# A change to a kernel

A Trainium2 kernel in raw Bass for eight cores. Each change is traced through the code before it is run; then its result is given, and at the end why.

## The inputs

From the reference program:

~~~python
kernel_name = 'mk_conv_preact_d1_conv_nchw128_cfd58e'
_drawn_inputs = setup_inputs
def setup_inputs(seed: int = 0):
    np.random.seed(seed)
    _w = jnp.asarray
    def _rec_inputs():
        import jax
        import jax.numpy as jnp
        _gk = jax.random.key(seed)
        x = -0.0003929 + 0.9999 * jax.random.normal(jax.random.fold_in(_gk, 1), (2, 128, 256, 256), jnp.float32)
        return x
    x = _rec_inputs()
    def _L0_conv_setup():
        import jax, jax.numpy as jnp
        import numpy as np
        BS = 4
        NH = 8
        DH = 32
        DIN = 128
        DOUT = 128
        H = 256
        W = 256
        B = 2
        key = jax.random.key(seed)
        k1, k2, k3 = jax.random.split(key, 3)
        x = jax.random.normal(k1, (B, DIN, H, W), jnp.float32)
        w_in = jax.random.normal(k2, (3 * NH * DH, DIN), jnp.float32) * 0.05
        b_in = jnp.full((3 * NH * DH,), 0.01, jnp.float32)
        w_out = jax.random.normal(k3, (DOUT, NH * DH), jnp.float32) * 0.05
        b_out = jnp.full((DOUT,), 0.01, jnp.float32)
        d = jnp.abs(jnp.arange(4 * BS, dtype=jnp.float32) - 2 * BS) ** 2.0
        vals = 1.0 / 16.0 * (d[:, None] + d[None, :]).reshape(-1)
        pce = jnp.tile(vals[None, :], (NH, 1)).astype(jnp.float32)
        return {'x': x, 'w_in': w_in, 'b_in': b_in, 'w_out': w_out, 'b_out': b_out, 'pce': pce}
    _L0_conv_all = _L0_conv_setup()
    _L0_conv_in = {k: v for k, v in _L0_conv_all.items() if k in ('w_in', 'b_in', 'w_out', 'b_out', 'pce', )}
    del _L0_conv_all
    return {
        "x": x,
        "L0_conv_w_in": _L0_conv_in["w_in"],
        "L0_conv_b_in": _L0_conv_in["b_in"],
        "L0_conv_w_out": _L0_conv_in["w_out"],
        "L0_conv_b_out": _L0_conv_in["b_out"],
        "L0_conv_pce": _L0_conv_in["pce"],
    }
def setup_inputs(seed=0):
    import zlib
    import numpy as np
    out = dict(_drawn_inputs(seed))
    spreads = {'L0_conv_b_in': (0.009999999776482582, 0.2), 'L0_conv_b_out': (0.009999999776482582, 0.2)}
    factors = {}
    for name, (base, spread) in spreads.items():
        noise = np.random.default_rng([zlib.crc32(name.encode()), seed]).standard_normal(out[name].shape)
        drawn = base * np.exp(spread * noise) if base else spread * noise
        out[name] = jnp.asarray(drawn.astype(out[name].dtype))
    for name, factor in factors.items():
        out[name] = (out[name] * factor).astype(out[name].dtype)
    return out
~~~

## The kernel

This version passes the check below.

~~~python
from contextlib import ExitStack
import concourse.bass as bass
from concourse import mybir
from concourse.alu_op_type import AluOpType as ALU
BATCH, CH, HEIGHT, WIDTH = 2, 128, 256, 256
HEADS, HEAD_DIM, BLOCK = 8, 32, 4
GROUP_CH = 4
EPS = 1e-5
SCALE = HEAD_DIM ** -0.5
PARTS = 128
HG = 2
HPG = HEADS // HG
HD = HEADS * HEAD_DIM
QB = BLOCK * BLOCK
WIN = 3 * BLOCK
WIN_KEYS = WIN * WIN
GROUP_Q = HPG * QB
STRIP = 2 * BLOCK
KROWS = STRIP + 2 * BLOCK
SPAN = 4 * BLOCK
QUADS = WIDTH // SPAN
PAIRS = QUADS // 2
PAIR_TOKENS = 2 * STRIP * SPAN
PAIR_BLOCKS = 2 * SPAN // BLOCK
KCOLS = WIDTH + 2 * BLOCK
WB = WIN // BLOCK
KB = KROWS // BLOCK
KCB = KCOLS // BLOCK
TILE_CB = PARTS // (KB * QB)
TILES = KCB // TILE_CB
PIECE = 2 * SPAN
PIECES = WIDTH // PIECE
PIECE_TOKENS = PIECE * STRIP
PIECE_CB = PIECE // BLOCK
BAND_B = STRIP // BLOCK
CB_KEYS = BAND_B * QB
PLAIN_ROWS, BLOCKED_ROWS = 0, 1
BLOCKED = 1.0e30
BIG = 3.0e38
CORES = 8
CORES_PER_IMAGE = CORES // BATCH
OWN_ROWS = HEIGHT // CORES_PER_IMAGE
STRIPS = OWN_ROWS // STRIP
BANDS = STRIPS + 1
ALL_PIECES = BANDS * PIECES
ALL_QUADS = STRIPS * QUADS
STAT_ROWS = 4
STAT_BUFS = 8
STAT_LOADS = HEIGHT // STAT_ROWS
STAT_PIECE = 512
STAT_PIECES = STAT_ROWS * WIDTH // STAT_PIECE
STAT_PARTS = (0, 3 * STAT_LOADS // 4, STAT_LOADS)
PT_OWN, PT_SHARED = 10, 6
WARM_UP, STAY_WARM = 40, 12
AHEAD = 3
LANES = 4
LOADED_EARLY = 4
EARLY = 2
def build(nc, x_image, x, x_own, w_in_t, b_in_c, w_out_t, b_out_c, pce, ident_d, group_avg_d, head_mask_d, edge_d, out):
    f32 = mybir.dt.float32
    f32r = mybir.dt.float32r
    ACT = mybir.ActivationFunctionType
    ctx = ExitStack()
    with ctx:
        def sb(name, shape, dtype=f32):
            return ctx.enter_context(nc.sbuf_tensor(name, shape, dtype))
        def pb(name):
            return ctx.enter_context(nc.psum_tensor(name, [PARTS, 512], f32))
        def sem(name):
            return ctx.enter_context(nc.semaphore(name))
        w_parts = sb("w_parts", [PARTS, 2, 3 * HD], f32r)
        w_out_parts = sb("w_out_parts", [PARTS, 2, HG, CH], f32r)
        b_in = sb("b_in", [PARTS, 3 * HG])
        b_out = sb("b_out", [PARTS, 1])
        ident = sb("ident", [PARTS, PARTS])
        group_avg = sb("group_avg", [PARTS, 2, PARTS])
        head_mask = sb("head_mask", [PARTS, 2])
        edge_block = sb("edge_block", [PARTS, 2])
        moments = sb("moments", [PARTS, 2, 2])
        var_eps = sb("var_eps", [PARTS, 1])
        minus_half = sb("minus_half", [PARTS, 1])
        norm = sb("norm", [PARTS, 3])
        b_all = sb("b_all", [PARTS, 3 * HG])
        bias_raw = sb("bias_raw", [PARTS, 2, WIN, WIN])
        bias_all = sb("bias_all", [PARTS, 2, 2, 3, WB, WB, QB])
        x_band = sb("x_band", [PARTS, 2, PIECES, PIECE_TOKENS])
        y_strip = sb("y_strip", [PARTS, 2, PAIRS, PAIR_TOKENS])
        xh_parts = sb("xh_parts", [PARTS, 2, 2, PIECE_TOKENS], f32r)
        k_all = sb("k_all", [PARTS, HG, KCB, KB, QB])
        q_all = sb("q_all", [PARTS, 2, HG, BAND_B, WIDTH // BLOCK, QB])
        v_stage = sb("v_stage", [PARTS, 2, 2, HD])
        v_all = sb("v_all", [PARTS, TILES, HD])
        raw_weights = v_stage[:].rearrange("p s h c -> p (s h c)")
        w_in = raw_weights[:, 0:3 * HD]
        w_out = raw_weights[:, 3 * HD:3 * HD + HG * CH].rearrange("p (g c) -> p g c", g=HG)
        stat_in = k_all[:].rearrange("p g c b k -> p (g c b k)")[:, 0:STAT_BUFS * STAT_ROWS * WIDTH].rearrange(
            "p (b n) -> p b n", b=STAT_BUFS)
        q_diag = sb("q_diag", [PARTS, 2, HG, 2, 4, 2 * QB])
        stats = q_diag[:].rearrange("p j g r i q -> p (j g r i q)")[:, 0:STAT_LOADS * STAT_PIECES * 6].rearrange(
            "p (a s) -> p a s", s=6)
        probs = sb("probs", [PARTS, 2, 2, 2, 2 * WB, KB, QB])
        minus_max = sb("minus_max", [PARTS, 2, 8])
        row_sum = sb("row_sum", [PARTS, 2, 8])
        inv_sum = sb("inv_sum", [PARTS, 2, 8])
        pt_sb = sb("pt_sb", [PARTS, 2 * PT_OWN + PT_SHARED, 2, HEADS, QB])
        o_parts = sb("o_parts", [PARTS, 2, HG, PAIR_TOKENS], f32r)
        kq_bank, v_bank, o_bank, y_bank = pb("kq_bank"), pb("v_bank"), pb("o_bank"), pb("y_bank")
        s_bank = [pb("s_bank0"), pb("s_bank1")]
        t_bank, th_bank = pb("t_bank"), pb("th_bank")
        loaded_const, bias_in, bias_swapped = sem("loaded_const"), sem("bias_in"), sem("bias_swapped")
        stat_loaded = [sem(f"stat_loaded{n}") for n in range(STAT_BUFS)]
        stat_read = sem("stat_read")
        dve_step, pool_step, tables_ready = sem("dve_step"), sem("pool_step"), sem("tables_ready")
        avg_in, avg_out, var_ready, rstd_ready = sem("avg_in"), sem("avg_out"), sem("var_ready"), sem("rstd_ready")
        mean_ready, mean_seen, bias_ready = sem("mean_ready"), sem("mean_seen"), sem("bias_ready")
        out_bias_made, out_bias_ready = sem("out_bias_made"), sem("out_bias_ready")
        cleared_pool = sem("cleared_pool")
        x_loaded = [sem(f"x_loaded{b}") for b in range(2)]
        x_piece, y_loaded, y_stored = (
            [sem(f"{name}{lane}") for lane in range(LANES)] for name in ("x_piece", "y_loaded", "y_stored"))
        xh_rounded, xh_split = sem("xh_rounded"), sem("xh_split")
        k_made, k_shifted, k_ready = sem("k_made"), sem("k_shifted"), sem("k_ready")
        q_made, q_biased, q_ready = sem("q_made"), sem("q_biased"), sem("q_ready")
        v_made, v_ready, v_shifted = sem("v_made"), sem("v_ready"), sem("v_shifted")
        v_placed = [sem("v_placed_even"), sem("v_placed_odd")]
        s_made, biased, exp_done, inverted, normed = (
            sem("s_made"), sem("biased"), sem("exp_done"), sem("inverted"), sem("normed"))
        t_made, pt_act, pt_dve = sem("t_made"), sem("pt_act"), sem("pt_dve")
        o_made, o_ready, o_split, y_made, y_ready = sem("o_made"), sem("o_ready"), sem("o_split"), sem("y_made"), sem("y_ready")
        N_CONST = 8
        N_BIAS = QB
        HALF_TILES = PIECE_CB // TILE_CB // 2
        V_MOVES = PIECE_CB // 2
        HALF = PARTS // TILE_CB
        PT_FULL, PT_LEFT, PT_RIGHT = (0, 4), (2, 6), (1, 5)
        def pt_place(J, place):
            own = J // 2 % 2 * PT_OWN
            if J % 2 == 0:
                return own + place
            return own + 8 + place if place < 2 else 2 * PT_OWN + place - 2
        PAIR_TILES = 2 * SPAN // BLOCK // TILE_CB
        V_SHIFTS = TILE_CB
        START = 64
        def at(n):
            return n + START
        def piece_number(b, k):
            return 2 * k + b if b < 2 else b * PIECES + k
        def band_and_piece(n):
            return (n % 2, n // 2) if n < 2 * PIECES else divmod(n, PIECES)
        PIECE_AT = {J: AHEAD + J for J in range(QUADS)}
        PIECE_AT |= {QUADS + 2 + 2 * m: n for m, n in enumerate(range(AHEAD + QUADS, ALL_PIECES))}
        LOAD_AT = {J - LOADED_EARLY: n for J, n in PIECE_AT.items() if n >= 2 * PIECES}
        STEPS = ALL_QUADS + 3
        def piece_seen(G, col):
            return piece_number(G + 1, min(col // PIECE, PIECES - 1))
        def q_bank(n):
            return kq_bank if n >= AHEAD else y_bank
        def slot(r, head):
            return head ^ 2 if r else head
        def window(par, i, r):
            return probs[:, par, i // 2, r, i % 2 * WB:(i % 2 + 1) * WB, r:r + WB, :].rearrange("p c b k -> p c (b k)")
        block = ctx.enter_context(nc.Block())
        @block.sync
        def _(sp):
            for produced in (*x_loaded, *x_piece, *y_loaded, *y_stored, *v_placed, v_shifted):
                sp.sem_inc(produced, START)
            def load_band(b):
                sp.dma_start(x_band[:, b], x[:, b]).then_inc(x_loaded[b], 16)
            def load_piece(n):
                b, k = band_and_piece(n)
                sp.wait_ge(xh_split, at(piece_number(b - 2, k) + 1))
                sp.wait_ge(x_piece[n % LANES], at(16 * ((n - 2 * PIECES) // LANES)))
                sp.dma_start(x_band[:, b % 2, k], x[:, b, k]).then_inc(x_piece[n % LANES], 16)
            def load_y(P):
                G, t = divmod(P, PAIRS)
                if G >= 2:
                    sp.wait_ge(y_stored[P % LANES], at(16 * ((P - 2 * PAIRS) // LANES + 1)))
                sp.wait_ge(y_loaded[P % LANES], at(16 * (P // LANES)))
                sp.dma_start(y_strip[:, G % 2, t], x_own[:, G, t]).then_inc(y_loaded[P % LANES], 16)
            def store_y(P):
                G, t = divmod(P, PAIRS)
                sp.wait_ge(y_ready, at(P + 1))
                sp.wait_ge(y_stored[P % LANES], at(16 * (P // LANES)))
                sp.dma_start(out[:, G, t], y_strip[:, G % 2, t]).then_inc(y_stored[P % LANES], 16)
            def place_v(n):
                b, k = band_and_piece(n)
                sp.wait_ge(v_ready, at(n + 1))
                sp.wait_ge(v_placed[n % 2], at(16 * V_MOVES * (n // 2)))
                if b >= 2:
                    sp.wait_ge(v_shifted, at(16 * V_SHIFTS * ((b - 2) * PAIRS + min(k + 2, PAIRS))))
                row0 = 0 if b == 0 else CB_KEYS
                for cb in range(PIECE_CB // 2):
                    tile, to = divmod(1 + k * PIECE_CB + cb, TILE_CB)
                    to = to * KB * QB + row0
                    sp.dma_start(v_all[to:to + CB_KEYS, tile:tile + HALF_TILES + 1:HALF_TILES],
                                 v_stage[cb * CB_KEYS:(cb + 1) * CB_KEYS, n % 2]).then_inc(v_placed[n % 2], 16)
            def shift_v(P):
                first = P % PAIRS * PAIR_TILES
                tiles = slice(first, first + PAIR_TILES if P % PAIRS < PAIRS - 1 else TILES)
                sp.wait_ge(o_made, at(P + 1))
                sp.wait_ge(v_shifted, at(16 * V_SHIFTS * P))
                for cb in range(TILE_CB):
                    to = cb * KB * QB
                    sp.dma_start(v_all[to:to + CB_KEYS, tiles],
                                 v_all[to + CB_KEYS:to + 2 * CB_KEYS, tiles]).then_inc(v_shifted, 16)
            consts = ((w_in, w_in_t), (w_out, w_out_t), (b_in[:], b_in_c), (b_out[:], b_out_c),
                      (ident[:], ident_d), (group_avg[:], group_avg_d), (head_mask[:], head_mask_d), (edge_block[:], edge_d))
            for n in range(STAT_LOADS):
                if n >= STAT_BUFS:
                    sp.wait_ge(stat_read, n - STAT_BUFS + 1)
                sp.dma_start(stat_in[:, n % STAT_BUFS, :], x_image[n]).then_inc(stat_loaded[n % STAT_BUFS], 16)
                if n == STAT_BUFS - 1:
                    for dst, src in consts:
                        sp.dma_start(dst, src).then_inc(loaded_const, 16)
            load_band(0)
            load_band(1)
            sp.wait_ge(cleared_pool, 2)
            for n in range(AHEAD):
                place_v(n)
            for J in range(STEPS):
                if J % 2 == 0 and 0 <= J // 2 - 2 < (STRIPS - 1) * PAIRS:
                    shift_v(J // 2 - 2)
                if J % 2 == 0 and J < ALL_QUADS:
                    load_y(J // 2)
                if J in LOAD_AT:
                    load_piece(LOAD_AT[J])
                if J in PIECE_AT:
                    place_v(PIECE_AT[J])
                if J % 2 == 1 and J >= 7:
                    store_y((J - 7) // 2)
            store_y(ALL_QUADS // 2 - 2)
            store_y(ALL_QUADS // 2 - 1)
            for lane in range(LANES):
                sp.wait_ge(y_stored[lane], at(16 * (ALL_QUADS // 2 // LANES)))
        @block.tensor
        def _(pe):
            for made in (k_made, q_made, v_made, s_made, t_made, o_made, y_made):
                pe.sem_inc(made, START)
            pe.wait_ge(loaded_const, 16 * N_CONST)
            pe.wait_ge(tables_ready, 1)
            pe.wait_ge(avg_in, 1)
            nc.tensor.matmul(o_bank[:, 0:2], group_avg[:, 0], moments[:, 0], start=True, stop=False)
            pe.wait_ge(stat_read, STAT_LOADS - 3)
            for m in range(WARM_UP):
                nc.tensor.transpose(t_bank[:, 0:PARTS], ident[:], ident[:])
            pe.wait_ge(avg_in, 2)
            nc.tensor.matmul(o_bank[:, 0:2], group_avg[:, 1], moments[:, 1], start=False, stop=True).then_inc(avg_out, 1)
            for m in range(STAY_WARM):
                nc.tensor.transpose(t_bank[:, 0:PARTS], ident[:], ident[:])
            pe.wait_ge(mean_ready, 1)
            for c in range(3 * HG):
                mm = nc.tensor.matmul(th_bank[:, c:c + 1], w_in[:, c * PARTS:(c + 1) * PARTS], norm[:, 2:3], start=True, stop=True)
            mm.then_inc(mean_seen, 1)
            PRODUCTS = ((0, 0), (0, 1), (1, 0))
            def project(bank, n, c0):
                for m, (x_part, w_part) in enumerate(PRODUCTS):
                    mm = nc.tensor.matmul(bank, w_parts[:, w_part, c0:c0 + PARTS], xh_parts[:, n % 2, x_part],
                                          start=m == 0, stop=m == len(PRODUCTS) - 1)
                return mm
            def project_k(n):
                pe.wait_ge(xh_split, at(n + 1))
                pe.wait_ge(k_ready, at(n))
                pe.wait_ge(q_biased, at(n))
                for g in range(HG):
                    mm = project(kq_bank[:, g * PIECE_TOKENS:(g + 1) * PIECE_TOKENS], n, (HG + g) * PARTS)
                mm.then_inc(k_made, 1)
            def project_q(n):
                pe.wait_ge(k_ready if n >= AHEAD else q_biased, at(n + 1 if n >= AHEAD else n))
                for g in range(HG):
                    mm = project(q_bank(n)[:, g * PIECE_TOKENS:(g + 1) * PIECE_TOKENS], n, g * PARTS)
                mm.then_inc(q_made, 1)
            def project_v(n):
                pe.wait_ge(v_ready, at(n))
                for half in range(2):
                    for m, (x_part, w_part) in enumerate(PRODUCTS):
                        mm = nc.tensor.matmul(
                            v_bank[:, half * HD:(half + 1) * HD],
                            xh_parts[:, n % 2, x_part, half * PARTS:(half + 1) * PARTS],
                            w_parts[:, w_part, 2 * HD:], start=m == 0, stop=m == len(PRODUCTS) - 1)
                mm.then_inc(v_made, 1)
            def scores(J, side):
                G, t = divmod(J, QUADS)
                if side == 0:
                    pe.wait_ge(q_ready, at(J + 1))
                    pe.wait_ge(k_ready, at(piece_seen(G, t * SPAN) + 1))
                else:
                    pe.wait_ge(k_ready, at(piece_seen(G, (t + 1) * SPAN) + 1))
                pe.wait_ge(biased, at(J * 8 + 4 * side))
                for i in (2 * side, 2 * side + 1):
                    cb = t * (SPAN // BLOCK) + i
                    to_key = WIN_KEYS * (i % 2)
                    for r in range(2):
                        for pair in range(HEADS // 2):
                            g, half = divmod(pair, 2)
                            rows = slice(half * HALF, (half + 1) * HALF)
                            to = 2 * QB * (pair ^ 1 if r else pair)
                            mm = nc.tensor.matmul(
                                s_bank[r][to:to + 2 * QB, to_key:to_key + WIN_KEYS],
                                q_diag[rows, J % 2, g, r, i],
                                k_all[rows, g, cb:cb + WB, r:r + WB, :].rearrange("p c b k -> p c (b k)"),
                                start=True, stop=True)
                mm.then_inc(s_made, 1)
            def transposes(J, pair):
                pe.wait_ge(normed, at(J * 8 + 4 * pair + 4))
                pe.wait_ge(pt_dve, at(J * 2 + pair))
                if pair == 0:
                    pe.wait_ge(out_bias_ready, 1)
                    pe.wait_ge(pt_act, at(J))
                for bank, place, cb in ((t_bank, 0, 0), (th_bank, pair, TILE_CB), (t_bank, 1, 2 * TILE_CB)):
                    keys_first = bank[:].rearrange("p (s r c) -> p s r c", s=2, r=2)
                    for r in range(2):
                        mm = nc.tensor.transpose(
                            keys_first[:, place, r],
                            probs[:, J % 2, pair, r, cb:cb + TILE_CB].rearrange("p c b k -> p (c b k)"), ident[:])
                mm.then_inc(t_made, 1)
            def weigh_v(J, g):
                G, t = divmod(J, QUADS)
                if g == 0:
                    pe.wait_ge(pt_act, at(J + 2))
                    pe.wait_ge(pt_dve, at(J * 2 + 4))
                    last = piece_seen(G, (t + 2) * SPAN)
                    for n in (last - 1, last):
                        pe.wait_ge(v_placed[n % 2], at(16 * V_MOVES * (n // 2 + 1)))
                    pe.wait_ge(o_split, at(J // 2))
                own, shared = pt_place(J, 0), pt_place(J + 1, 2)
                for m, (tile, place, i0, i1) in enumerate((
                        (2, own + 6, 2, 6), (0, own, 0, 2), (4, shared + 4, 6, 8), (1, own + 2, 0, 4), (3, shared, 4, 8))):
                    for h in range(HPG):
                        head = g * HPG + h
                        step = HEADS + slot(1, head) - head
                        p = pt_sb[:, place:place + i1 - i0].rearrange("p s r h q -> p s (r h) q")[:, :, head:head + step + 1:step]
                        o = o_bank[HEAD_DIM * h:HEAD_DIM * (h + 1), g * PAIR_TOKENS:(g + 1) * PAIR_TOKENS].rearrange(
                            "p (r i q) -> p i r q", r=2, i=PAIR_BLOCKS)
                        mm = nc.tensor.matmul(o[:, i0:i1], v_all[:, 2 * t + tile, head * HEAD_DIM:(head + 1) * HEAD_DIM], p,
                                              start=m == 0, stop=m == 4)
                if g == HG - 1:
                    mm.then_inc(o_made, 1)
            def project_out(J):
                pe.wait_ge(o_split, at(J // 2 + 1))
                pe.wait_ge(y_ready, at(J // 2))
                for m, (o_part, w_part) in enumerate(PRODUCTS):
                    for g in range(HG):
                        mm = nc.tensor.matmul(y_bank[:, 0:PAIR_TOKENS], w_out_parts[:, w_part, g], o_parts[:, o_part, g],
                                              start=m == 0 and g == 0, stop=m == len(PRODUCTS) - 1 and g == HG - 1)
                mm.then_inc(y_made, 1)
            def project_bias():
                pe.wait_ge(bias_ready, 1)
                for g in range(HG):
                    mm = nc.tensor.matmul(th_bank[:, 0:1], w_out[:, g], b_all[:, 2 * HG + g:2 * HG + g + 1],
                                          start=g == 0, stop=g == HG - 1)
                mm.then_inc(out_bias_made, 1)
            for n in range(AHEAD):
                if n == EARLY:
                    scores(0, 0)
                project_k(n)
                project_q(n)
                if n == 0:
                    project_bias()
                project_v(n)
            for J in range(STEPS):
                for side in range(2):
                    if J + side < ALL_QUADS:
                        scores(J + side, 1 - side)
                    if 0 <= J - 1 < ALL_QUADS:
                        transposes(J - 1, side)
                    if J % 2 == 1 and 0 <= J - 3 < ALL_QUADS:
                        weigh_v(J - 3, side)
                    if side == 0 and J in PIECE_AT:
                        project_k(PIECE_AT[J])
                        project_v(PIECE_AT[J])
                    if side == 1 and J in PIECE_AT:
                        project_q(PIECE_AT[J])
                if J % 2 == 0 and J >= 4:
                    project_out(J - 4)
        @block.scalar
        def _(act):
            for q in range(QB):
                ww, hh = q // BLOCK, q % BLOCK
                src = bass.AP(pce.tensor, 16 * (BLOCK - ww) + (BLOCK - hh), [[256, HEADS], [16, WIN], [1, WIN]])
                act.dma_start(bias_raw[q::QB, 0], src).then_inc(bias_in, 16)
            act.wait_ge(bias_in, 16 * N_BIAS)
            for pair in range(HEADS // 2):
                to, src = pair * 2 * QB, (pair ^ 1) * 2 * QB
                act.dma_start(bias_raw[to:to + 2 * QB, 1], bias_raw[src:src + 2 * QB, 0]).then_inc(bias_swapped, 16)
            act.wait_ge(loaded_const, 16 * N_CONST)
            for produced in (k_ready, q_biased, exp_done, pt_act, o_ready):
                act.sem_inc(produced, START)
            def keep_k(n):
                b, k = band_and_piece(n)
                act.wait_ge(k_made, at(n + 1))
                if b >= 2:
                    act.wait_ge(k_shifted, at(n - 2 * PIECES + 1))
                row0 = 0 if b == 0 else BAND_B
                for g in range(HG):
                    ins = nc.scalar.activation(
                        k_all[:, g, 1 + k * PIECE_CB:1 + (k + 1) * PIECE_CB, row0:row0 + BAND_B, :].rearrange("p c b k -> p c (b k)"),
                        kq_bank[:, g * PIECE_TOKENS:(g + 1) * PIECE_TOKENS].rearrange("p (c k) -> p c k", k=CB_KEYS),
                        ACT.Identity, bias=b_all[:, HG + g:HG + g + 1])
                ins.then_inc(k_ready, 1)
            def bias_q(n):
                b, k = band_and_piece(n)
                act.wait_ge(q_made, at(n + 1))
                for g in range(HG):
                    ins = nc.scalar.activation(
                        q_all[:, b % 2, g, :, k * PIECE_CB:(k + 1) * PIECE_CB, :],
                        q_bank(n)[:, g * PIECE_TOKENS:(g + 1) * PIECE_TOKENS].rearrange("p (c b q) -> p b c q", b=BAND_B, q=QB),
                        ACT.Identity, bias=b_all[:, g:g + 1])
                ins.then_inc(q_biased, 1)
            def exps(J, i):
                for r in range(2):
                    n = 2 * i + r
                    act.wait_ge(biased, at(J * 8 + n + 1))
                    w = window(J % 2, i, r)
                    nc.scalar.activation(w, w, ACT.Exp, bias=minus_max[:, J % 2, n:n + 1], scale=-1.0,
                                         accum_out=row_sum[:, J % 2, n:n + 1]).then_inc(exp_done, 1)
            def keep_pt_halves(J):
                act.wait_ge(t_made, at(J * 2 + 2))
                for parts, places in ((slice(0, HALF), PT_LEFT), (slice(HALF, PARTS), PT_RIGHT)):
                    first, second = (pt_place(J, place) for place in places)
                    ins = nc.scalar.activation(
                        pt_sb[parts, first:second + 1:second - first].rearrange("p s r h q -> p s (r h q)"),
                        th_bank[parts].rearrange("p (s c) -> p s c", s=2), ACT.Copy)
                ins.then_inc(pt_act, 1)
            def keep_o(P):
                act.wait_ge(o_made, at(P + 1))
                act.wait_ge(y_made, at(P))
                nc.scalar.activation(o_parts[:, 0].rearrange("p g n -> p (g n)"), o_bank[:], ACT.Copy).then_inc(o_ready, 1)
            nc.scalar.activation(row_sum[:, 0, 0:1], ident[:, 0:1], ACT.Exp)
            act.wait_ge(bias_ready, 1)
            for n in range(AHEAD):
                keep_k(n)
                bias_q(n)
            for J in range(STEPS):
                if J % 2 == 0 and J >= 4:
                    keep_o(J // 2 - 2)
                for i in range(4):
                    if J < ALL_QUADS:
                        exps(J, i)
                    if i == 3 and 0 <= J - 1 < ALL_QUADS:
                        keep_pt_halves(J - 1)
                    if i == 1 and J in PIECE_AT:
                        keep_k(PIECE_AT[J])
                if J in PIECE_AT:
                    bias_q(PIECE_AT[J])
        @block.gpsimd
        def _(pool):
            nc.gpsimd.memset(minus_half[:], -0.5).then_inc(cleared_pool, 1)
            nc.gpsimd.memset(v_all[:], 0.0).then_inc(cleared_pool, 1)
            nc.gpsimd.memset(pt_sb[:], 0.0).then_inc(cleared_pool, 1)
            pool.wait_ge(cleared_pool, 3)
            chain = [0]
            def then(ins):
                chain[0] += 1
                ins.then_inc(pool_step, 1)
                pool.wait_ge(pool_step, chain[0])
            pool.wait_ge(loaded_const, 16 * N_CONST)
            then(nc.gpsimd.tensor_copy(w_parts[:, 0], w_in))
            then(nc.gpsimd.tensor_tensor(w_parts[:, 1], w_in, w_parts[:, 0], ALU.subtract))
            then(nc.gpsimd.tensor_copy(w_out_parts[:, 0], w_out))
            then(nc.gpsimd.tensor_tensor(w_out_parts[:, 1], w_out, w_out_parts[:, 0], ALU.subtract))
            pool.wait_ge(bias_in, 16 * N_BIAS)
            pool.wait_ge(bias_swapped, 16 * HEADS // 2)
            for row in range(2):
                for blocked in range(2):
                    variant = BLOCKED_ROWS if blocked else PLAIN_ROWS
                    for col in range(3):
                        for cb in range(WB):
                            raw = bias_raw[:, row, cb * BLOCK:(cb + 1) * BLOCK, :].rearrange("p w (b h) -> p b w h", h=BLOCK)
                            then(nc.gpsimd.tensor_copy(
                                bias_all[:, row, variant, col, cb].rearrange("p b (w h) -> p b w h", h=BLOCK), raw))
                    tables = bias_all[:, row, variant]
                    edge = tables[:, 0, 0]
                    then(nc.gpsimd.tensor_scalar(edge, edge, BLOCKED, None, ALU.add))
                    edge = tables[:, 2, WB - 1]
                    then(nc.gpsimd.tensor_scalar(edge, edge, BLOCKED, None, ALU.add))
                    if blocked:
                        edge = tables[:, :, :, 0 if row == 0 else WB - 1].rearrange("p v c k -> p (v c) k")
                        then(nc.gpsimd.tensor_scalar(edge, edge, edge_block[:, row:row + 1], None, ALU.add))
            pool.sem_inc(tables_ready, 1)
            pool.wait_ge(var_ready, 1)
            nc.gpsimd.tensor_tensor(norm[:, 1:2], var_eps[:], minus_half[:], ALU.pow).then_inc(rstd_ready, 1)
            for produced in (q_ready, normed, k_shifted):
                pool.sem_inc(produced, START)
            def spread_q(J):
                G, t = divmod(J, QUADS)
                pool.wait_ge(q_biased, at(piece_seen(G, t * SPAN) + 1))
                pool.wait_ge(s_made, at(2 * (J - 1)))
                for g in range(HG):
                    for r in range(2):
                        q = q_all[:, (G + r) % 2, g, 1 - r, 4 * t:4 * (t + 1), :]
                        ins = nc.gpsimd.tensor_tensor(
                            q_diag[:, J % 2, g, r].rearrange("p i (h q) -> p h i q", h=2),
                            q.unsqueeze(1).to_broadcast([PARTS, 2, 4, QB]),
                            head_mask[:].unsqueeze(2).unsqueeze(3).to_broadcast([PARTS, 2, 4, QB]), ALU.mult)
                ins.then_inc(q_ready, 1)
            def norms(J, i):
                pool.wait_ge(inverted, at(J * 4 + i + 1))
                for r in range(2):
                    n = 2 * i + r
                    w = window(J % 2, i, r)
                    nc.gpsimd.tensor_scalar(w, w, inv_sum[:, J % 2, n:n + 1], 1.0, ALU.mult, ALU.mult).then_inc(normed, 1)
            def shift_k(n):
                b, k = band_and_piece(n)
                pool.wait_ge(s_made, at(2 * ((b - 2) * QUADS + min(2 * k + 3, QUADS))))
                cols = k_all[:, :, 1 + k * PIECE_CB:1 + (k + 1) * PIECE_CB]
                pool.wait_ge(k_ready, at(piece_number(b - 1, k) + 1))
                for g in range(HG):
                    ins = nc.gpsimd.tensor_copy(cols[:, g, :, 0:BAND_B].rearrange("p c b k -> p c (b k)"),
                                                cols[:, g, :, BAND_B:].rearrange("p c b k -> p c (b k)"))
                ins.then_inc(k_shifted, 1)
            spread_q(0)
            spread_q(1)
            for J in range(ALL_QUADS):
                norms(J, 0)
                norms(J, 1)
                n = PIECE_AT.get(J + 1, 0)
                if n >= 2 * PIECES:
                    shift_k(n)
                if J + 2 < ALL_QUADS:
                    spread_q(J + 2)
                norms(J, 2)
                norms(J, 3)
        @block.vector
        def _(dve):
            chain = [0]
            def then(ins):
                chain[0] += 1
                ins.then_inc(dve_step, 1)
                dve.wait_ge(dve_step, chain[0])
            for produced in (xh_rounded, xh_split, v_ready, biased, inverted, pt_dve, o_split, y_ready):
                dve.sem_inc(produced, START)
            nc.vector.memset(probs[:], 0.0)
            def channel_statistics(part):
                n0, n1 = STAT_PARTS[part:part + 2]
                for n in range(n0, n1):
                    buf_no = n % STAT_BUFS
                    dve.wait_ge(stat_loaded[buf_no], (n // STAT_BUFS + 1) * 16)
                    for k in range(STAT_PIECES):
                        ins = nc.vector.bn_stats(stats[:, n * STAT_PIECES + k, :],
                                                 stat_in[:, buf_no, k * STAT_PIECE:(k + 1) * STAT_PIECE])
                    ins.then_inc(stat_read, 1)
                dve.wait_ge(stat_read, n1)
                m = moments[:, part]
                then(nc.vector.bn_aggr(m, stats[:, n0 * STAT_PIECES:n1 * STAT_PIECES].rearrange("p a s -> p (a s)")))
                then(nc.vector.tensor_tensor(var_eps[:], m[:, 0:1], m[:, 0:1], ALU.mult))
                nc.vector.tensor_tensor(m[:, 1:2], m[:, 1:2], var_eps[:], ALU.add).then_inc(avg_in, 1)
            for part in range(2):
                channel_statistics(part)
            nc.vector.memset(k_all[:, :, 0].rearrange("p g b k -> p g (b k)"), 0.0)
            nc.vector.memset(k_all[:, :, KCB - 1].rearrange("p g b k -> p g (b k)"), 0.0)
            dve.wait_ge(avg_out, 1)
            avg = o_bank[:, 0:2]
            then(nc.vector.tensor_copy(norm[:, 0:1], avg[:, 0:1]))
            then(nc.vector.tensor_tensor(var_eps[:], norm[:, 0:1], norm[:, 0:1], ALU.mult))
            then(nc.vector.tensor_tensor(var_eps[:], avg[:, 1:2], var_eps[:], ALU.subtract))
            nc.vector.tensor_scalar(var_eps[:], var_eps[:], EPS, None, ALU.add).then_inc(var_ready, 1)
            dve.wait_ge(rstd_ready, 1)
            nc.vector.tensor_tensor(norm[:, 2:3], norm[:, 0:1], norm[:, 1:2], ALU.mult).then_inc(mean_ready, 1)
            def round_x(n):
                b, k = band_and_piece(n)
                if b < 2:
                    dve.wait_ge(x_loaded[b], at(16))
                else:
                    dve.wait_ge(x_piece[n % LANES], at(16 * ((n - 2 * PIECES) // LANES + 1)))
                dve.wait_ge(v_made, at(n - 1))
                dve.wait_ge(q_made, at(n - 1))
                nc.vector.tensor_scalar(xh_parts[:, n % 2, 0], x_band[:, b % 2, k], norm[:, 1:2], None,
                                        ALU.mult).then_inc(xh_rounded, 1)
            def split_x(n):
                b, k = band_and_piece(n)
                dve.wait_ge(xh_rounded, at(n + 1))
                nc.vector.scalar_tensor_tensor(out=xh_parts[:, n % 2, 1], in0=x_band[:, b % 2, k], scalar=norm[:, 1:2],
                                               in1=xh_parts[:, n % 2, 0], op0=ALU.mult, op1=ALU.subtract).then_inc(xh_split, 1)
            def keep_v(n):
                dve.wait_ge(v_made, at(n + 1))
                dve.wait_ge(v_placed[n % 2], at(16 * V_MOVES * (n // 2)))
                nc.vector.tensor_copy(v_stage[:, n % 2].rearrange("p s c -> p (s c)"), v_bank[:]).then_inc(v_ready, 1)
            def add_bias(J, i):
                G, t = divmod(J, QUADS)
                if i % 2 == 0:
                    dve.wait_ge(t_made, at(J * 2 + i // 2 - 3))
                dve.wait_ge(s_made, at(J * 2 + i // 2 + 1))
                col = 0 if t == 0 and i == 0 else 2 if t == QUADS - 1 and i == 3 else 1
                for r in range(2):
                    n = 2 * i + r
                    at_edge = (G == 0 and r == 0) or (G == STRIPS - 1 and r == 1)
                    nc.vector.tensor_tensor_reduce(
                        out=window(J % 2, i, r),
                        in0=s_bank[r][:, WIN_KEYS * (i % 2):WIN_KEYS * (i % 2 + 1)].rearrange("p (c k) -> p c k", c=WB),
                        in1=bias_all[:, r, BLOCKED_ROWS if at_edge else PLAIN_ROWS, col].rearrange("p c b k -> p c (b k)"),
                        scale=1.0, scalar=BIG, op0=ALU.add, op1=ALU.min,
                        accum_out=minus_max[:, J % 2, n:n + 1]).then_inc(biased, 1)
            def invert(J, i):
                dve.wait_ge(exp_done, at(J * 8 + 2 * i + 2))
                nc.vector.reciprocal(inv_sum[:, J % 2, 2 * i:2 * i + 2],
                                     row_sum[:, J % 2, 2 * i:2 * i + 2]).then_inc(inverted, 1)
            def keep_pt(J, pair):
                dve.wait_ge(t_made, at(J * 2 + pair + 1))
                first, second = pt_place(J, PT_FULL[pair]), pt_place(J, PT_FULL[pair] + 3)
                places = pt_sb[:, first:second + 1:second - first].rearrange("p s r h q -> p s (r h q)")
                nc.vector.tensor_copy(places, t_bank[:].rearrange("p (s c) -> p s c", s=2)).then_inc(pt_dve, 1)
            def split_o(P):
                dve.wait_ge(o_ready, at(P + 1))
                nc.vector.tensor_tensor(o_parts[:, 1].rearrange("p g n -> p (g n)"), o_bank[:],
                                        o_parts[:, 0].rearrange("p g n -> p (g n)"), ALU.subtract).then_inc(o_split, 1)
            def residual(P):
                G, t = divmod(P, PAIRS)
                dve.wait_ge(y_loaded[P % LANES], at(16 * (P // LANES + 1)))
                dve.wait_ge(y_made, at(P + 1))
                y = y_strip[:, G % 2, t]
                nc.vector.scalar_tensor_tensor(out=y, in0=y_bank[:, 0:PAIR_TOKENS], scalar=b_out[:], in1=y,
                                               op0=ALU.add, op1=ALU.add).then_inc(y_ready, 1)
            dve.wait_ge(tables_ready, 1)
            for n in range(AHEAD + 1):
                round_x(n)
                split_x(n)
                if n == 0:
                    dve.wait_ge(mean_seen, 1)
                    nc.vector.tensor_tensor(b_all[:], b_in[:], th_bank[:, 0:3 * HG], ALU.subtract).then_inc(bias_ready, 1)
                if n == 1:
                    dve.wait_ge(out_bias_made, 1)
                    nc.vector.tensor_tensor(b_out[:], b_out[:], th_bank[:, 0:1], ALU.add).then_inc(out_bias_ready, 1)
                if n > 0:
                    keep_v(n - 1)
                if n == EARLY:
                    add_bias(0, 0)
                    add_bias(0, 1)
            for J in range(STEPS):
                live = J < ALL_QUADS
                if 0 <= J - 1 < ALL_QUADS:
                    invert(J - 1, 2)
                    invert(J - 1, 3)
                if J % 2 == 1 and J >= 5:
                    residual((J - 5) // 2)
                if live:
                    add_bias(J, 2)
                    add_bias(J, 3)
                if J % 2 == 0 and J >= 4:
                    split_o(J // 2 - 2)
                if 0 <= J - 1 < ALL_QUADS:
                    keep_pt(J - 1, 0)
                if live:
                    invert(J, 0)
                    invert(J, 1)
                if J in PIECE_AT:
                    keep_v(PIECE_AT[J])
                if J + 1 < ALL_QUADS:
                    add_bias(J + 1, 0)
                    add_bias(J + 1, 1)
                if 0 <= J - 1 < ALL_QUADS:
                    keep_pt(J - 1, 1)
                if J + 1 in PIECE_AT:
                    round_x(PIECE_AT[J + 1])
                    split_x(PIECE_AT[J + 1])
            residual(ALL_QUADS // 2 - 1)
def kernel(x, L0_conv_w_in, L0_conv_b_in, L0_conv_w_out, L0_conv_b_out, L0_conv_pce):
    import numpy as np
    import concourse.bacc as bacc
    from concourse.bass_utils import run_bass_kernel_spmd
    x, w_in, b_in, w_out, b_out, pce = (
        np.asarray(a) for a in (x, L0_conv_w_in, L0_conv_b_in, L0_conv_w_out, L0_conv_b_out, L0_conv_pce))
    head_of = np.arange(PARTS) // HEAD_DIM
    group_of = np.arange(PARTS) // GROUP_CH
    shared = {
        "w_in_d": np.ascontiguousarray(w_in.T),
        "b_in_d": np.ascontiguousarray(b_in.reshape(-1, PARTS).T),
        "w_out_d": np.ascontiguousarray(w_out.T.reshape(HG, PARTS, CH).transpose(1, 0, 2)),
        "b_out_d": np.ascontiguousarray(b_out.reshape(CH, 1)),
        "pce_d": np.ascontiguousarray(pce),
        "ident_d": np.eye(PARTS, dtype=np.float32),
        "group_avg_d": np.ascontiguousarray(np.stack([
            (group_of[:, None] == group_of[None, :]).astype(np.float32) * np.float32((n1 - n0) / STAT_LOADS / GROUP_CH)
            for n0, n1 in zip(STAT_PARTS, STAT_PARTS[1:])], axis=1)),
        "head_mask_d": np.where(head_of[:, None] % 2 == np.arange(2)[None, :], np.float32(-SCALE), np.float32(0)),
    }
    padded = np.pad(x, ((0, 0), (0, 0), (BLOCK, BLOCK), (0, 0)))
    def in_bands(rows):
        blocks = rows.reshape(CH, BANDS, BAND_B, BLOCK, PIECES, PIECE_CB, BLOCK)
        return np.ascontiguousarray(blocks.transpose(0, 1, 4, 5, 2, 6, 3)).reshape(CH, BANDS, PIECES, PIECE_TOKENS)
    def in_pairs(rows):
        blocks = rows.reshape(CH, STRIPS, 2, BLOCK, PAIRS, PAIR_BLOCKS, BLOCK)
        return np.ascontiguousarray(blocks.transpose(0, 1, 4, 2, 5, 6, 3)).reshape(CH, STRIPS, PAIRS, PAIR_TOKENS)
    def in_rows(pairs):
        blocks = pairs.reshape(CH, STRIPS, PAIRS, 2, PAIR_BLOCKS, BLOCK, BLOCK)
        return blocks.transpose(0, 1, 3, 6, 2, 4, 5).reshape(CH, OWN_ROWS, WIDTH)
    arrays = []
    for core in range(CORES):
        b, part = divmod(core, CORES_PER_IMAGE)
        edges = [BLOCKED if part == 0 else 0.0, BLOCKED if part == CORES_PER_IMAGE - 1 else 0.0]
        arrays.append(shared | {
            "x_image_d": np.ascontiguousarray(
                x[b].reshape(CH, STAT_LOADS, STAT_ROWS * WIDTH).transpose(1, 0, 2)),
            "x_d": in_bands(padded[b, :, part * OWN_ROWS:(part + 1) * OWN_ROWS + 2 * BLOCK]),
            "x_own_d": in_pairs(x[b, :, part * OWN_ROWS:(part + 1) * OWN_ROWS]),
            "edge_d": np.tile(np.array(edges, np.float32), (PARTS, 1)),
        })
    nc = bacc.Bacc("TRN2", target_bir_lowering=False, num_devices=CORES)
    aps = {n: nc.dram_tensor(n, a.shape, mybir.dt.float32, kind="ExternalInput").ap() for n, a in arrays[0].items()}
    out = nc.dram_tensor("out_d", (CH, STRIPS, PAIRS, PAIR_TOKENS), mybir.dt.float32, kind="ExternalOutput").ap()
    build(nc, aps["x_image_d"], aps["x_d"], aps["x_own_d"], aps["w_in_d"], aps["b_in_d"], aps["w_out_d"], aps["b_out_d"], aps["pce_d"],
          aps["ident_d"], aps["group_avg_d"], aps["head_mask_d"], aps["edge_d"], out)
    r = run_bass_kernel_spmd(nc, arrays, core_ids=list(range(CORES)))
    parts = [in_rows(r.results[core]["out_d"]) for core in range(CORES)]
    return np.stack([np.concatenate(parts[b * CORES_PER_IMAGE:(b + 1) * CORES_PER_IMAGE], axis=1) for b in range(BATCH)])
~~~

## The check

Each version is built for the chip and then run in the instruction-level simulator with its race detector on. The run must end, and the outputs must be finite and agree with the reference within bounds. A version can fail by a data race, a semaphore race, a deadlock, NaN or inf, wrong values, a read of memory that it has not written, or a refusal by the build. The simulator fills memory that was never written with NaN and refuses most reads of bytes that still belong to an earlier tile. The race detector takes semaphore waits and drains, with what follows from them, as order. Queue order serves between TensorE's matmuls and transposes, except in the row-tile case below; on another engine it does not order a compute instruction's write after an earlier compute instruction's read, whatever the distance. It also counts as data races, when nothing orders them, two engines on one PSUM bank and 32-partition quadrant, reads included; two matmuls from different row tiles of one tiling mode into one bank and quadrant; and two Pool instructions in which different Q7 cores both read or both write the same 16 partitions, the cores being counted from each operand's start partition. A wait on an engine's compute instruction covers its earlier compute instructions. Most reads of SBUF or PSUM bytes last written under another tensor's name are refused, padding included.

## Change 1, to the kernel above

~~~diff
--- before.py
+++ after.py
@@ -155,6 +155,13 @@
             return piece_number(G + 1, min(col // PIECE, PIECES - 1))
         def q_bank(n):
             return kq_bank if n >= AHEAD else y_bank
+        def whole_tiles(J, pair):
+            return v_bank if J == ALL_QUADS - 1 and pair == 1 else t_bank
+        def halves_of(P):
+            return tuple((g, g + 1) for g in range(HG)) if P == ALL_QUADS // 2 - 1 else ((0, HG),)
+        def o_columns(P, g0, g1):
+            bank = kq_bank if P == ALL_QUADS // 2 - 1 and g0 == 1 else o_bank
+            return bank[:, g0 * PAIR_TOKENS:g1 * PAIR_TOKENS]
         def slot(r, head):
             return head ^ 2 if r else head
         def window(par, i, r):
@@ -302,11 +309,15 @@
                 mm.then_inc(s_made, 1)
             def transposes(J, pair):
                 pe.wait_ge(normed, at(J * 8 + 4 * pair + 4))
-                pe.wait_ge(pt_dve, at(J * 2 + pair))
+                if whole_tiles(J, pair) is t_bank:
+                    pe.wait_ge(pt_dve, at(J * 2 + pair))
+                else:
+                    pe.wait_ge(v_ready, at(ALL_PIECES))
                 if pair == 0:
                     pe.wait_ge(out_bias_ready, 1)
                     pe.wait_ge(pt_act, at(J))
-                for bank, place, cb in ((t_bank, 0, 0), (th_bank, pair, TILE_CB), (t_bank, 1, 2 * TILE_CB)):
+                whole = whole_tiles(J, pair)
+                for bank, place, cb in ((whole, 0, 0), (th_bank, pair, TILE_CB), (whole, 1, 2 * TILE_CB)):
                     keys_first = bank[:].rearrange("p (s r c) -> p s r c", s=2, r=2)
                     for r in range(2):
                         mm = nc.tensor.transpose(
@@ -322,6 +333,8 @@
                     for n in (last - 1, last):
                         pe.wait_ge(v_placed[n % 2], at(16 * V_MOVES * (n // 2 + 1)))
                     pe.wait_ge(o_split, at(J // 2))
+                    if J == ALL_QUADS - 2:
+                        pe.wait_ge(q_biased, at(ALL_PIECES))
                 own, shared = pt_place(J, 0), pt_place(J + 1, 2)
                 for m, (tile, place, i0, i1) in enumerate((
                         (2, own + 6, 2, 6), (0, own, 0, 2), (4, shared + 4, 6, 8), (1, own + 2, 0, 4), (3, shared, 4, 8))):
@@ -329,19 +342,25 @@
                         head = g * HPG + h
                         step = HEADS + slot(1, head) - head
                         p = pt_sb[:, place:place + i1 - i0].rearrange("p s r h q -> p s (r h) q")[:, :, head:head + step + 1:step]
-                        o = o_bank[HEAD_DIM * h:HEAD_DIM * (h + 1), g * PAIR_TOKENS:(g + 1) * PAIR_TOKENS].rearrange(
+                        o = o_columns(J // 2, g, g + 1)[HEAD_DIM * h:HEAD_DIM * (h + 1)].rearrange(
                             "p (r i q) -> p i r q", r=2, i=PAIR_BLOCKS)
                         mm = nc.tensor.matmul(o[:, i0:i1], v_all[:, 2 * t + tile, head * HEAD_DIM:(head + 1) * HEAD_DIM], p,
                                               start=m == 0, stop=m == 4)
-                if g == HG - 1:
+                if g + 1 in [g1 for g0, g1 in halves_of(J // 2)]:
                     mm.then_inc(o_made, 1)
             def project_out(J):
-                pe.wait_ge(o_split, at(J // 2 + 1))
-                pe.wait_ge(y_ready, at(J // 2))
-                for m, (o_part, w_part) in enumerate(PRODUCTS):
+                P = J // 2
+                last = P == ALL_QUADS // 2 - 1
+                if not last:
+                    pe.wait_ge(o_split, at(P + 1))
+                pe.wait_ge(y_ready, at(P))
+                for part, products in ((0, PRODUCTS[:2]), (1, PRODUCTS[2:])):
                     for g in range(HG):
-                        mm = nc.tensor.matmul(y_bank[:, 0:PAIR_TOKENS], w_out_parts[:, w_part, g], o_parts[:, o_part, g],
-                                              start=m == 0 and g == 0, stop=m == len(PRODUCTS) - 1 and g == HG - 1)
+                        if last:
+                            pe.wait_ge(o_split if part else o_ready, at(P + g + 1))
+                        for m, (o_part, w_part) in enumerate(products):
+                            mm = nc.tensor.matmul(y_bank[:, 0:PAIR_TOKENS], w_out_parts[:, w_part, g], o_parts[:, o_part, g],
+                                                  start=part == 0 and g == 0 and m == 0, stop=part == 1 and g == HG - 1)
                 mm.then_inc(y_made, 1)
             def project_bias():
                 pe.wait_ge(bias_ready, 1)
@@ -422,9 +441,11 @@
                         th_bank[parts].rearrange("p (s c) -> p s c", s=2), ACT.Copy)
                 ins.then_inc(pt_act, 1)
             def keep_o(P):
-                act.wait_ge(o_made, at(P + 1))
                 act.wait_ge(y_made, at(P))
-                nc.scalar.activation(o_parts[:, 0].rearrange("p g n -> p (g n)"), o_bank[:], ACT.Copy).then_inc(o_ready, 1)
+                for n, (g0, g1) in enumerate(halves_of(P)):
+                    act.wait_ge(o_made, at(P + n + 1))
+                    nc.scalar.activation(o_parts[:, 0, g0:g1].rearrange("p g n -> p (g n)"),
+                                         o_columns(P, g0, g1), ACT.Copy).then_inc(o_ready, 1)
             nc.scalar.activation(row_sum[:, 0, 0:1], ident[:, 0:1], ACT.Exp)
             act.wait_ge(bias_ready, 1)
             for n in range(AHEAD):
@@ -598,11 +619,13 @@
                 dve.wait_ge(t_made, at(J * 2 + pair + 1))
                 first, second = pt_place(J, PT_FULL[pair]), pt_place(J, PT_FULL[pair] + 3)
                 places = pt_sb[:, first:second + 1:second - first].rearrange("p s r h q -> p s (r h q)")
-                nc.vector.tensor_copy(places, t_bank[:].rearrange("p (s c) -> p s c", s=2)).then_inc(pt_dve, 1)
+                nc.vector.tensor_copy(places, whole_tiles(J, pair)[:].rearrange("p (s c) -> p s c", s=2)).then_inc(pt_dve, 1)
             def split_o(P):
-                dve.wait_ge(o_ready, at(P + 1))
-                nc.vector.tensor_tensor(o_parts[:, 1].rearrange("p g n -> p (g n)"), o_bank[:],
-                                        o_parts[:, 0].rearrange("p g n -> p (g n)"), ALU.subtract).then_inc(o_split, 1)
+                for n, (g0, g1) in enumerate(halves_of(P)):
+                    dve.wait_ge(o_ready, at(P + n + 1))
+                    nc.vector.tensor_tensor(o_parts[:, 1, g0:g1].rearrange("p g n -> p (g n)"),
+                                            o_columns(P, g0, g1),
+                                            o_parts[:, 0, g0:g1].rearrange("p g n -> p (g n)"), ALU.subtract).then_inc(o_split, 1)
             def residual(P):
                 G, t = divmod(P, PAIRS)
                 dve.wait_ge(y_loaded[P % LANES], at(16 * (P // LANES + 1)))
@@ -635,9 +658,11 @@
                 if live:
                     add_bias(J, 2)
                     add_bias(J, 3)
+                if J == ALL_QUADS:
+                    keep_pt(J - 1, 0)
                 if J % 2 == 0 and J >= 4:
                     split_o(J // 2 - 2)
-                if 0 <= J - 1 < ALL_QUADS:
+                if 0 <= J - 1 < ALL_QUADS - 1:
                     keep_pt(J - 1, 0)
                 if live:
                     invert(J, 0)
~~~

### Trace

1. The diff, hunk by hunk.
 - Helpers: `whole_tiles` picks `v_bank` for (127, 1), otherwise `t_bank`. `halves_of` gives two halves for P = 63, otherwise one. `o_columns` picks `kq_bank[:, 256:512]` for P = 63 with g0 = 1, otherwise `o_bank`.
 - `transposes`: bank choice, plus `v_ready` at(72) in place of a `pt_dve` wait.
 - `weigh_v`: an extra `q_biased` wait at J = 126, the output bank, and `o_made` twice for P = 63.
 - `project_out`: loop reordered; the last pair waits per half on `o_ready` and `o_split`.
 - `keep_o`, `split_o`: per half. `keep_pt`: source bank. Vector loop: `keep_pt(127, 0)` moves ahead of `split_o(62)`.

2. Constants: STRIPS = 8, QUADS = 16, ALL_QUADS = 128, ALL_PIECES = 72, STEPS = 131, PAIR_TOKENS = 256, HG = 2. The last pair is P = 63 (J = 126, 127). On TensorE, trip 128 runs `transposes(127, 0/1)` and `project_out(124)`; trip 129 runs `weigh_v(126, 0/1)`; trip 130 runs `project_out(126)`. The last PIECE_AT trip is 18 + 2·52 = 122, for piece 71.

3. Is `v_bank` free when `transposes(127, 1)` writes it? Its last writer is `project_v(71)` on the same queue at trip 122, and its last reader is `keep_v(71)`, which raises `v_ready` for the 72nd time. `pe.wait_ge(v_ready, at(ALL_PIECES))` demands exactly that count. The bank is a full [128, 512] tensor, so `"p (s r c) -> p s r c"` fits, and places 0 and 1 with both r fill all 512 columns that `keep_pt` reads. No different tensor name is involved in that read.

4. The removed `pt_dve` at(255) wait protected `t_bank` from being overwritten before `keep_pt(127, 0)`. Does anything else rely on it? The write to `t_bank` no longer happens for (127, 1). `th_bank` is guarded by `pt_act` at(127) at pair 0, earlier on the same queue, and `keep_pt_halves(127)` waits for `t_made` at(256). `probs` is only read here, after `normed` at(1024). So VectorE reading `t_bank` while TensorE writes `v_bank` and `th_bank` touches three different banks, which the Trainium skill's PSUM page describes as running clean.

5. Does `keep_pt(127, 1)` find the right data? It waits `t_made` at(256), which only `transposes(127, 1)` can supply, and reads `v_bank` via the same helper. ScalarE then reads `th_bank`, a different bank. `pt_dve` keeps one increment per call: `keep_pt(J-1, 0)` runs in trips 1–127 through the narrowed condition and in trip 128 through the new one, giving 256 in all, in order. `weigh_v(126, 0)` waits for at(256).

6. Can the moved `keep_pt(127, 0)` deadlock? In trip 128 VectorE does `invert(127, 2/3)`, then waits `t_made` at(255). That needs `normed` at(1020), fed by `invert(127, 0/1)` in trip 127; `pt_dve` at(254), from `keep_pt(126, 1)` in trip 127; and `pt_act` at(127), from ScalarE trip 127. None needs `split_o(62)`. TensorE reaches `project_out(124)`, which needs `o_split` at(63), only after both transposes, and the second needs only `normed` at(1024) and `v_ready`. No cycle.

7. Could that earlier copy overwrite `pt_sb` places still being read? `weigh_v(124, ·)` is in TensorE trip 127, before `transposes(127, 0)`, so `t_made` at(255) covers its reads. No remaining product before `weigh_v(126)` reads `pt_sb`.

8. Is `kq_bank` free for `weigh_v(126, 1)`? The last occupant is Q of piece 71, read by `bias_q(71)`, which makes `q_biased` reach 72 increments. `pe.wait_ge(q_biased, at(ALL_PIECES))` sits in the g == 0 call, before both halves. ScalarE runs `keep_k(71)` before it, so K's read is covered too.

9. PSUM accumulation in the new bank: each head's m = 0 matmul has `start`, with output on partitions 32h..32h+31, one quadrant. By the PSUM page, that clears the bits of the whole bank for that quadrant. The five tiles then cover i 2–6, 0–2, 6–8, 0–4, 4–8: columns with clear bits are overwritten and set ones added. Stale Q values therefore never enter. Half 0 in `o_bank` is the same with the other columns idle. Operand shape: 256 = 2·8·16, and the slice `[32h:32h+32]` applies to a two-dimensional view. All contractions are K = 128, so there are no differing row tiles.

10. Counting `o_made`: for P < 63, `[2]` matches only g = 1, giving 63 increments. For P = 63, `[1, 2]` matches both, giving 64 and 65. `shift_v` waits only up to P = 55. `keep_o(63)` waits `y_made` at(63), then at(64) and at(65). At(64) lets ScalarE read `o_bank` while TensorE still writes `kq_bank`: two banks, so no collision. The swapped wait order is harmless because `y_made` at(63) comes from trip 128, before `weigh_v(126)`.

11. `split_o(63)`: half 0 waits `o_ready` at(64) and reads `o_bank`, while ScalarE's second copy reads `kq_bank`; half 1 waits at(65) and then reads `kq_bank`. Is there an overlap? ScalarE's increment for each half fires on that copy's completion, so neither bank has two readers. Each VectorE operation has one PSUM input and one SBUF input, which is legal.

12. `o_parts` overwrites: `keep_o(63)` waits for `y_made` at(63), meaning `project_out(124)` has finished reading both parts. `split_o(63)` inherits that through `o_ready`. Closed for both halves.

13. `project_out(126)`: part 0 with g = 0, 1 waits `o_ready` at(64), at(65) and uses `(0,0),(0,1)`; part 1 waits `o_split` at(64), at(65) and uses `(1,0)`. Six products as before, one start first, one stop last. The order of additions differs only in rounding. `y_ready` at(63) frees `y_bank`: `residual(62)` runs in VectorE trip 129 after `y_made` at(63). `residual(63)` waits at(64), supplied once. For P < 63 the `o_split` at(P + 1) wait still precedes all six matmuls.

14. Semaphores: each of `o_made`, `o_ready`, `o_split`, `v_ready` and `q_biased` is raised by a single engine, including its START, so the new waits meet ordered increments only.

15. Forecast: no fault was found. The riskiest new access is the `kq_bank[:, 256:512]` write for the last pair, closed by `pe.wait_ge(q_biased, at(ALL_PIECES))`; next is the `v_bank` transpose, closed by the `v_ready` wait. The version should pass.

Verdict before the run: it passes the check (chance of passing: 93 in 100).

### Result

The version passed the check.

## Why change 1 passed

A near version failed with a data race:

~~~text
PsumBankConflict: PSUM bank conflict (core 0): Activation READ(o_bank) and the earlier PE WRITE(o_bank) both use PSUM bank 2, partitions 0-31, and nothing orders them: the earlier instruction is PE instruction #9921 and engine Activation is only synchronized with PE instructions through #9908.
Prior Instruction I-13602 :  PE Matmult out=[dt.float32@o_bank_set+256:[[512, 32], [16, 4], [128, 2], [1, 16]]] in=[dt.float32@pt_sb_set+3136:[[6656, 128], [256, 4], [160, 2], [1, 16]], dt.float32@v_all_set+7552:[[8448, 128], [1, 32]]] start_tensor_calc=False stop_tensor_calc=False tile_size=(128, 32) tile_position=(0, 0) 
[cut]
~~~

From that version to this one:

~~~diff
--- before.py
+++ after.py
@@ -160,4 +160,7 @@
         def halves_of(P):
             return tuple((g, g + 1) for g in range(HG)) if P == ALL_QUADS // 2 - 1 else ((0, HG),)
+        def o_columns(P, g0, g1):
+            bank = kq_bank if P == ALL_QUADS // 2 - 1 and g0 == 1 else o_bank
+            return bank[:, g0 * PAIR_TOKENS:g1 * PAIR_TOKENS]
         def slot(r, head):
             return head ^ 2 if r else head
@@ -331,4 +334,6 @@
                         pe.wait_ge(v_placed[n % 2], at(16 * V_MOVES * (n // 2 + 1)))
                     pe.wait_ge(o_split, at(J // 2))
+                    if J == ALL_QUADS - 2:
+                        pe.wait_ge(q_biased, at(ALL_PIECES))
                 own, shared = pt_place(J, 0), pt_place(J + 1, 2)
                 for m, (tile, place, i0, i1) in enumerate((
@@ -338,5 +343,5 @@
                         step = HEADS + slot(1, head) - head
                         p = pt_sb[:, place:place + i1 - i0].rearrange("p s r h q -> p s (r h) q")[:, :, head:head + step + 1:step]
-                        o = o_bank[HEAD_DIM * h:HEAD_DIM * (h + 1), g * PAIR_TOKENS:(g + 1) * PAIR_TOKENS].rearrange(
+                        o = o_columns(J // 2, g, g + 1)[HEAD_DIM * h:HEAD_DIM * (h + 1)].rearrange(
                             "p (r i q) -> p i r q", r=2, i=PAIR_BLOCKS)
                         mm = nc.tensor.matmul(o[:, i0:i1], v_all[:, 2 * t + tile, head * HEAD_DIM:(head + 1) * HEAD_DIM], p,
@@ -441,5 +446,5 @@
                     act.wait_ge(o_made, at(P + n + 1))
                     nc.scalar.activation(o_parts[:, 0, g0:g1].rearrange("p g n -> p (g n)"),
-                                         o_bank[:, g0 * PAIR_TOKENS:g1 * PAIR_TOKENS], ACT.Copy).then_inc(o_ready, 1)
+                                         o_columns(P, g0, g1), ACT.Copy).then_inc(o_ready, 1)
             nc.scalar.activation(row_sum[:, 0, 0:1], ident[:, 0:1], ACT.Exp)
             act.wait_ge(bias_ready, 1)
@@ -620,5 +625,5 @@
                     dve.wait_ge(o_ready, at(P + n + 1))
                     nc.vector.tensor_tensor(o_parts[:, 1, g0:g1].rearrange("p g n -> p (g n)"),
-                                            o_bank[:, g0 * PAIR_TOKENS:g1 * PAIR_TOKENS],
+                                            o_columns(P, g0, g1),
                                             o_parts[:, 0, g0:g1].rearrange("p g n -> p (g n)"), ALU.subtract).then_inc(o_split, 1)
             def residual(P):
~~~

The last pair's output is split so that ScalarE can copy half 0 while TensorE still computes half 1. The checker's stated rule is that two engines on one PSUM bank and 32-partition quadrant race unless ordered, reads included, and disjoint columns do not help. The near version kept both halves in `o_bank`.

Its message fits a recount. The output at `o_bank_set+256` is half 1. The `v_all_set+7552` operand is tile 29, head 4, the fourth tile of `weigh_v(126, 1)`. That is the 13th matmul after half 0's last, and 9908 + 13 = 9921. ScalarE had waited only for half 0's `o_made`, so its read of `o_bank` was unordered with that write. The original kernel was protected because `o_made` was raised only after g = 1; earlier pairs still are.

Here `bank = kq_bank if P == ALL_QUADS // 2 - 1 and g0 == 1 else o_bank` moves half 1 to another bank, in the matmul and in both readers. That also parts ScalarE's copy of half 1 from VectorE's read of half 0. The borrowed bank is free because `pe.wait_ge(q_biased, at(ALL_PIECES))` needs all 72 query copies, the last of which is the final read of `kq_bank` before the borrowing (the first three copies read `y_bank`). The same order already follows from `scores(127, 0)`, earlier on TensorE's queue: it waits for `q_ready` at(128), and `spread_q(127)` raises that only after its own wait for `q_biased` at(72). A version without that wait was not run.

On a chip. No chip run of this version is shown, and a pass in the simulator leaves that open.

The trace in hindsight. The forecast was right. Step 10 decided it: half 0 is read from `o_bank` while half 1 is written to `kq_bank`, which is the pair the near version's message reports inside one bank. Step 8 closes the borrowed bank and step 11 the two readers. Recounted: 72 pieces, last piece at trip 122, `o_made` 64 and 65 for the last pair, `normed` 1024, `pt_dve` 256. The pass agrees with the deadlock check in step 6 and the `v_bank` borrowing in steps 3 to 5. No step rested on left-out lines.

To carry over. When a PSUM hand-over between engines is split into halves with a semaphore count each, check that the half being read and the half being written lie in different banks, since disjoint columns of one bank and quadrant still conflict. Then check that a borrowed bank's last reader is waited for.
